# A change to a kernel

A Trainium2 kernel in raw Bass. Each change is traced through the code before it is run; then its result is given, and at the end why.

## The inputs

From the reference program:

~~~python
kernel_name = 'mk_conv_seq_d1_conv_nhwc128_r2_d59a15'
~~~

The reference program's inputs, by name, type and shape:

~~~text
x: float32 [32, 32, 32, 64]
L0_conv_ln1_g: float32 [64]
L0_conv_ln1_b: float32 [64]
L0_conv_qkv_w: float32 [64, 192]
L0_conv_qkv_b: float32 [192]
L0_conv_proj_w: float32 [64, 64]
L0_conv_proj_b: float32 [64]
L0_conv_rpb: float32 [225, 4]
L0_conv_ln2_g: float32 [64]
L0_conv_ln2_b: float32 [64]
L0_conv_fc1_w: float32 [64, 256]
L0_conv_fc1_b: float32 [256]
L0_conv_fc2_w: float32 [256, 64]
L0_conv_fc2_b: float32 [64]
~~~

## The kernel

This version passes the check below. Parts that the changes do not touch are left out, as marked.

~~~python
from contextlib import ExitStack
import numpy as np
import concourse.bass as bass
from concourse import mybir
F32 = mybir.dt.float32
ACT = mybir.ActivationFunctionType
ALU = mybir.AluOpType
AXX = mybir.AxisListType.X
P = 128
BATCH, SIDE, C = 32, 32, 64
WIN, SHIFT, HEADS = 8, 4, 4
HD = C // HEADS
N = WIN * WIN
FF = 4 * C
GI = P // SIDE
GROUPS = BATCH // GI
ROW = SIDE * C
PIECE = WIN * C
PIECES = ROW // PIECE
QUADS = (SIDE // WIN) * GI
BANK = 512
IMG = 4 * P
EPS = 1e-5
NEG = -1e9
def rel_pos_index():
    at = np.stack(np.meshgrid(np.arange(WIN), np.arange(WIN), indexing="ij")).reshape(2, -1)
    rel = (at[:, :, None] - at[:, None, :]).transpose(1, 2, 0) + (WIN - 1)
    return rel[..., 0] * (2 * WIN - 1) + rel[..., 1]
def shift_masks():
    region = np.zeros((SIDE, SIDE), np.int32)
    parts = (slice(0, -WIN), slice(-WIN, -SHIFT), slice(-SHIFT, None))
    for a, hs in enumerate(parts):
        for b, ws in enumerate(parts):
            region[hs, ws] = 3 * a + b
    k = SIDE // WIN
    win = region.reshape(k, WIN, k, WIN).transpose(0, 2, 1, 3).reshape(k, k, N)
    out = np.zeros((2, N, 2, 2, N), np.float32)
    for v, wi in enumerate((0, k - 1)):
        for wj in range(k):
            differ = win[wi, wj][:, None] != win[wi, wj][None, :]
            out[wj % 2, :, v, wj // 2, :] = np.where(differ, NEG, 0.0)
    return out.reshape(P, 2 * P)
TR_LAG, PV_LAG, TAIL = 2, 3, 5
LN_SLOTS = {"sum": (0, 0, 1, 1), "centre": (1, 2, 3, 4), "square": (3, 4, 5, 6),
            "square_sum": (4, 5, 6, 7), "rstd": (5, 6, 7, 8), "scale": (8, 9, 10, 11)}
def ln_pieces(stage, s):
    return [i for i, at in enumerate(LN_SLOTS[stage]) if at == s]
def group_slots(last):
    return range(QUADS + TAIL if last else QUADS)
def at_lag(g, s, lag, first, last):
    q = s - lag
    if (q < 0 and first) or q >= QUADS:
        return None
    return q % QUADS, QUADS * g + q + 1
def count_of(g, s, lag):
    return (QUADS // 2) * g + (s - lag) // 2 + 1
def bank_tasks(first, last):
    k = QUADS // GI
    tasks = [(0, "VT", 0), (0, "K", 1), (1, "Q", 1), (2, "V", 1), (3, "VT", 1),
             (k, "K", 2), (k + 1, "Q", 2), (k + 2, "V", 2), (k + 3, "VT", 2), (k + 3, "PROJ", 0),
             (2 * k, "K", 3), (2 * k, "Q", 3), (2 * k + 1, "V", 3), (2 * k + 3, "VT", 3),
             (2 * k + 3, "PROJ", 1), (3 * k + 3, "PROJ", 2)]
    if not first:
        tasks += [(3, "PROJ", -1), (4, "YT", 0), (5, "YT", 1), (6, "YT", 2), (6, "YT", 3)]
    if not last:
        tasks += [(2 * k + 2, "XT", 0), (2 * k + 3, "XT", 1), (3 * k, "XT", 2), (3 * k, "XT", 3),
                  (3 * k + 1, "K", GI), (3 * k + 2, "Q", GI), (3 * k + 3, "V", GI)]
    else:
        tasks += [(QUADS + 3, "PROJ", 3)] + [(QUADS + 4, "YT", 4 + j) for j in range(4)]
    return sorted(tasks, key=lambda task: task[0])
FIRST_TASKS = [("XT", 0), ("XT", 1), ("XT", 2), ("XT", 3), ("K", 0), ("Q", 0), ("V", 0)]
GROUP_FILLS = len(bank_tasks(False, False)) // 2
FIRST_FILLS = (len(FIRST_TASKS) + len(bank_tasks(True, False))) // 2
ALL_FILLS = FIRST_FILLS + (GROUPS - 2) * GROUP_FILLS + len(bank_tasks(False, True)) // 2
assert len(bank_tasks(False, False)) % 2 == len(bank_tasks(False, True)) % 2 == 0
assert (len(FIRST_TASKS) + len(bank_tasks(True, False))) % 2 == 0
def tasks_of(g, first, last):
    start = len(FIRST_TASKS) if first else 0
    before = 0 if first else FIRST_FILLS + GROUP_FILLS * (g - 1)
    return [(s, kind, i, (start + t) % 2, before + (start + t) // 2)
            for t, (s, kind, i) in enumerate(bank_tasks(first, last))]
def places(g, first, last):
    if first:
        found = {task: (t % 2, t // 2) for t, task in enumerate(FIRST_TASKS)}
    else:
        before = FIRST_FILLS + GROUP_FILLS * (g - 2)
        found = {(kind, i % GI): (t % 2, before + t // 2)
                 for t, (_, kind, i) in enumerate(bank_tasks(False, False)) if i == GI}
    return found | {(kind, i): (b, n) for _, kind, i, b, n in tasks_of(g, first, last)}
PARAM_COLUMNS = [("wqkv", 3 * P), ("gain", 2), ("shift", 2), ("bqkv", 3), ("bf1", 2), ("bproj", 1),
                 ("bf2", 1), ("rpb", HEADS * N), ("mask", 2 * P), ("wproj", P), ("w1", 4 * P),
                 ("w2", 2 * C)]
def build(nc, x_d, params_d, out_d):
    with ExitStack() as ctx:
        def sb(name, *shape):
            return ctx.enter_context(nc.sbuf_tensor(name, [P, *shape], F32))
        def sem(name):
            return ctx.enter_context(nc.semaphore(name))
        bank = [ctx.enter_context(nc.psum_tensor(f"bank{i}", [P, BANK], F32)) for i in range(8)]
        x = sb("x", GROUPS * ROW)
        xn = sb("xn", ROW)
        xT = sb("xT", GI * IMG)
        yT = sb("yT", GI * IMG)
        qT = [sb(f"qT{i}", IMG) for i in range(2)]
        kT = [sb(f"kT{i}", IMG) for i in range(2)]
        vT = [sb(f"vT{i}", IMG) for i in range(2)]
        kX = [sb(f"kX{i}", 2 * HEADS, IMG) for i in range(2)]
        vX = [sb(f"vX{i}", 4 * 2 * HEADS, 2 * HD) for i in range(2)]
        probs = [sb(f"probs{i}", BANK) for i in range(4)]
        probsT = [sb(f"probsT{i}", BANK) for i in range(2)]
        oT = [sb(f"oT{i}", IMG) for i in range(2)]
        rT = [sb(f"rT{i}", P) for i in range(2)]
        recip = [sb(f"recip{i}", P) for i in range(4)]
        negmax = [sb(f"negmax{i}", 8) for i in range(4)]
# ... lines 115 to 123 left out
        eps = sb("eps", SIDE)
        inverse = [sb(f"inverse{i}", 2 * HEADS) for i in range(4)]
        ident = sb("ident", P)
        bias = [sb(f"bias{i}", BANK) for i in range(2)]
        params = sb("params", sum(width for _, width in PARAM_COLUMNS))
        def param(name):
            at = 0
            for other, width in PARAM_COLUMNS:
                if other == name:
                    return params[:, at:at + width]
                at += width
        wraw = param("wqkv").rearrange("q (t o) -> q t o", t=3)
        w1raw = param("w1").rearrange("q (t o) -> q t o", t=4)
        w2 = param("w2").rearrange("q (t o) -> q t o", t=2)
        wproj, rpb, mask = param("wproj"), param("rpb"), param("mask")
        gain, shift, bqkv_raw, bf1_raw = (param(k) for k in ("gain", "shift", "bqkv", "bf1"))
        bproj, bf2 = param("bproj"), param("bf2")
        wqkv = sb("wqkv", 3, P)
        w1 = sb("w1", 4, P)
        bqkv = sb("bqkv", 3)
        bf1 = sb("bf1", 2)
        xT2 = [sb(f"xT2_{i}", BANK) for i in range(2)]
        hidden = [sb(f"hidden{i}", 4, BANK) for i in range(1)] + [kX[1][:, 0:4, :]]
# ... lines 147 to 149 left out
        outs = bank[4:6]
        work = bank[6:8]
        x_loaded, params_in = sem("x_loaded"), sem("params_in")
        pool_ready, zeroed = sem("pool_ready"), sem("zeroed")
        params_ready, bias_made = sem("params_ready"), sem("bias_made")
        scores_ready = [sem(f"scores_ready{i}") for i in range(2)]
        scores_taken = [sem(f"scores_taken{i}") for i in range(2)]
        negmax_ready = sem("negmax_ready")
        shifted = sem("shifted")
# ... lines 159 to 165 left out
        outs_taken = [sem(f"outs_taken{i}") for i in range(2)]
        work_ready = [sem(f"work_ready{i}") for i in range(2)]
        work_taken = [sem(f"work_taken{i}") for i in range(2)]
        kX_loaded = [sem(f"kX_loaded{i}") for i in range(2)]
# ... lines 170 to 176 left out
        COPIES = SIDE // WIN * 2
        KX_DMAS = 2 * HEADS
        S = GROUPS * PIECES
# ... lines 180 to 203 left out
            def group(g, first, last, load_ahead):
                for s, kind, i, b, before in tasks_of(g, first, last):
                    if kind == "K":
                        sp.wait_ge(work_taken[b], before + 1)
                        spread_keys(i % 2)
                        if i == 1 and load_ahead:
                            sp.wait_ge(x_loaded, 16 * COPIES * (g + 2))
                            load(g + 2)
# ... lines 212 to 222 left out
        def _(pool):
# ... lines 224 to 237 left out
            def rstd(n, u, cols):
                pool.wait_ge(ln_sq, u)
                nc.gpsimd.tensor_tensor(stat_var[:, cols], stat_sq[:, cols], eps[:, cols], ALU.add)\
                  .then_inc(ln_var, 1)
                pool.wait_ge(ln_var, n + 1)
                nc.gpsimd.tensor_tensor(stat_rstd[:, cols], stat_var[:, cols], minus_half[:, cols],
                                        ALU.pow).then_inc(ln_rstd, 1)
                pool.wait_ge(ln_rstd, n + 1)
# ... lines 246 to 248 left out
            def scale(j):
                chunk = xn[:, j * PIECE:(j + 1) * PIECE].rearrange("q (a f) -> q a f", f=C)
                r = stat_rstd[:, j * WIN:(j + 1) * WIN].unsqueeze(2).to_broadcast([P, WIN, C])
                nc.gpsimd.tensor_tensor(chunk, chunk, r, ALU.mult).then_inc(xn_ready, 1)
# ... lines 253 to 268 left out
            def chunk_cols(j):
                return slice(j * WIN, (j + 1) * WIN)
# ... lines 271 to 273 left out
                centre_piece(0, i)
            for j in range(PIECES):
                rstd(j, j + 1, chunk_cols(j))
            def group(g, first, last):
                for s in range(QUADS):
                    pool.wait_ge(negmax_ready, QUADS * g + s + 1)
                    top = negmax[s % 4][:, :].unsqueeze(2).to_broadcast([P, 8, N])
                    e = probs[s % 4][:, :].rearrange("q (a m) -> q a m", m=N)
                    nc.gpsimd.tensor_tensor(e, e, top, ALU.add).then_inc(shifted, 1)
                    u = PIECES * (g + 1)
                    for i in ln_pieces("centre", s):
                        if last:
                            if i < 3:
                                centre2(i, i)
                            continue
                        if i == 0:
                            mean(g + 1, u + PIECES, every)
                        centre_piece(g + 1, i)
                    for j in ln_pieces("rstd", s):
                        if not last:
                            rstd(u + j, u + j + 1, chunk_cols(j))
                        elif j == 0:
                            rstd(u, u + 1, chunk_cols(0))
                    for j in ln_pieces("scale", s):
                        if not last or j == 0:
                            scale(j)
            group(0, True, False)
            with pool.Fori(1, GROUPS - 1) as g:
                group(g, False, False)
            group(GROUPS - 1, False, True)
            def scale2(s, r):
                rstd(S + s, S + s + 1, chunk_cols(r))
                scale(r)
# ... lines 307 to 316 left out
        def _(dve):
            def row_sum(src, cols, n, u):
                if not isinstance(n, int) or n:
                    dve.wait_ge(ln_mean, n)
                nc.vector.tensor_reduce(stat_sum[:, cols], src.rearrange("q (a f) -> q a f", f=C), AXX,
                                        ALU.add, negate=True).then_inc(ln_sum, 1)
            def square_sum(j, r, u):
                dve.wait_ge(ln_squares, u + 1)
                nc.vector.tensor_reduce(stat_sq[:, r * WIN:(r + 1) * WIN],
                                        squares[j % 2][:, :].rearrange("q (a f) -> q a f", f=C),
                                        AXX, ALU.add).then_inc(ln_sq, 1)
# ... lines 328 to 343 left out
            for v in range(2):
# ... lines 345 to 348 left out
                nc.vector.tensor_tensor(bias[v][:, :].rearrange("q (h p m) -> q h p m", h=HEADS, p=2),
                                        r, m, ALU.add).then_inc(bias_made, 1)
            for j in range(PIECES):
                square_sum(j, j, j)
            for j in range(PIECES):
                dve.wait_ge(ln_rstd, j + 1)
                chunk = xn[:, j * PIECE:(j + 1) * PIECE].rearrange("q (a f) -> q a f", f=C)
                r = stat_rstd[:, j * WIN:(j + 1) * WIN].unsqueeze(2).to_broadcast([P, WIN, C])
                nc.vector.tensor_tensor(chunk, chunk, r, ALU.mult).then_inc(xn_ready, 1)
            dve.wait_ge(bias_made, 2)
            def sum2(s, r):
                row_sum(x[:, bass.ds(s * PIECE, PIECE)], slice(r * WIN, (r + 1) * WIN),
                        GROUPS + (s - 3 if not isinstance(s, int) or s > 3 else 0), S + s)
            def group(g, first, last):
                tasks = tasks_of(g, first, last)
                for s in group_slots(last):
                    if s < QUADS:
# ... lines 366 to 375 left out
                    if at := at_lag(g, s, 1, first, last):
                        q, n = at
                        dve.wait_ge(probs_ready, n)
                        nc.vector.tensor_reduce(rowsum[q % 4][:, :],
                                                probs[q % 4][:, :].rearrange("q (a m) -> q a m", m=N),
                                                AXX, ALU.add).then_inc(sum_ready, 1)
                    if at := at_lag(g, s, PV_LAG, first, last):
                        q, n = at
                        b = q % 2
                        dve.wait_ge(rT_copied[b], count_of(g, s, PV_LAG))
                        nc.vector.tensor_tensor(oT[q // 4 % 2][:, q % 4 * P:(q % 4 + 1) * P],
                                                outs[b][:, 0:P], rT[b][:, :], ALU.mult)\
                          .then_inc(outs_taken[b], 1)
                    if at := at_lag(g, s, 1, first, last):
                        q, n = at
                        dve.wait_ge(sum_ready, n)
                        nc.vector.reciprocal(inverse[q % 4][:, :], rowsum[q % 4][:, :])\
                          .then_inc(inverse_ready, 1)
# ... lines 394 to 403 left out
                        if not last or j < 2:
                            square_sum(j, j, PIECES * (g + 1) + j)
                    for ts, kind, j, b, fill in tasks:
                        if ts != s or kind != "YT":
                            continue
                        dve.wait_ge(work_ready[b], fill + 1)
                        G = g if j >= 4 else g - 1
                        j %= 4
# ... lines 412 to 420 left out
                        for p, col in ((0, 2 * WIN), (1, 0)):
                            dst = x[:, bass.ds(G * ROW + col * C, SHIFT * C)]\
                                .rearrange("q (c f) -> q c f", f=C)
                            done = nc.vector.tensor_tensor(dst, src[:, :, p, :], dst, ALU.add)
                        done.then_inc(work_taken[b], 1)
            group(0, True, False)
            with dve.Fori(1, GROUPS - 1) as g:
                group(g, False, False)
            group(GROUPS - 1, False, True)
            for b in range(2):
                dve.wait_ge(work_taken[b], ALL_FILLS)
            def step(s, x_in, copy, add):
                if copy:
                    dve.wait_ge(xT2_ready, s + 2)
                    nc.vector.tensor_copy(xT2[(s + 1) % 2 if isinstance(s, int) else x_in][:, :],
                                          bank[0][:, :]).then_inc(xT2_copied, 1)
                if add:
                    dve.wait_ge(y2_ready, s - 1)
                    dst = x[:, bass.ds((s - 2) * PIECE, PIECE)]
                    nc.vector.tensor_tensor(dst, bank[6][:, :], dst, ALU.add).then_inc(out_ready, 1)
# ... lines 441 to 454 left out
        def _(act):
            def square(j, r, u, centred_u):
                act.wait_ge(ln_centred, centred_u)
                if not isinstance(u, int) or u >= 2:
                    act.wait_ge(ln_sq, u - 1)
                nc.scalar.activation(squares[j % 2][:, :], xn[:, r * PIECE:(r + 1) * PIECE], ACT.Square,
                                     scale=float(C) ** -0.5).then_inc(ln_squares, 1)
            def take(kind, i, b, fill):
                act.wait_ge(work_ready[b], fill + 1)
                src, par = work[b], i % 2
                if kind == "XT":
                    p, c0 = i // 2, i % 2 * 4
                    dst = xT[:, :].rearrange("q (i p r c) -> q p c i r", p=2, r=WIN, c=WIN)
                    done = nc.scalar.activation(
                        dst[:, p, c0:c0 + 4],
                        src[:, :].rearrange("q (c i r) -> q c i r", c=4, r=WIN), ACT.Copy)
                elif kind == "Q":
                    done = nc.scalar.activation(qT[par][:, :], src[:, :], ACT.Identity,
                                                bias=bqkv[:, 0:1], scale=float(HD) ** -0.5)
                elif kind == "K":
                    done = nc.scalar.activation(kT[par][:, :], src[:, :], ACT.Identity,
                                                bias=bqkv[:, 1:2])
                elif kind == "V":
                    done = nc.scalar.activation(vT[par][:, :], src[:, :], ACT.Identity,
                                                bias=bqkv[:, 2:3])
                elif kind == "VT":
                    for p in range(2):
                        half = slice(N * p, N * (p + 1))
                        done = nc.scalar.activation(
                            vX[par][half, :, HD * p:HD * (p + 1)],
                            src[half, :].rearrange("q (a d) -> q a d", d=HD), ACT.Copy)
                elif kind == "PROJ":
                    for w in range(2):
                        dst = yT[:, :].rearrange("q (w c i y r) -> q w i y r c", w=2, c=WIN, i=GI,
                                                 y=SIDE // WIN)
                        done = nc.scalar.activation(
                            dst[:, w, i],
                            src[:, :].rearrange("q (y w r c) -> q w y r c", y=SIDE // WIN, w=2,
                                                r=WIN)[:, w],
                            ACT.Identity, bias=bproj[:, 0:1])
                done.then_inc(work_taken[b], 1)
            act.wait_ge(params_in, 16)
            act.wait_ge(params_ready, 2)
            scale = float(HD) ** -0.5
            nc.scalar.activation(bqkv[:, 1:3], bank[0][:, 1:3], ACT.Copy).then_inc(params_ready, 1)
            nc.scalar.activation(bqkv[:, 0:1], bank[0][:, 0:1], ACT.Copy, scale=scale)\
              .then_inc(params_ready, 1)
            nc.scalar.activation(bf1[:, :], bank[0][:, 3:5], ACT.Copy).then_inc(params_ready, 1)
            for j in range(PIECES):
                square(j, j, j, PIECES if j == 3 else j + 2)
            for t, (kind, i) in enumerate(FIRST_TASKS):
                take(kind, i, t % 2, t // 2)
            def square2(s, r):
                square(r, r, S + s, S + s + 1)
            def group(g, first, last):
                tasks = tasks_of(g, first, last)
                for s in group_slots(last):
                    for ts, kind, i, b, fill in tasks:
                        if ts == s and kind not in ("YT", "PROJ"):
                            take(kind, i, b, fill)
                    if at := at_lag(g, s, 1, first, last):
                        q, n = at
                        act.wait_ge(shifted, n)
                        nc.scalar.activation(probs[q % 4][:, :], probs[q % 4][:, :], ACT.Exp)\
                          .then_inc(probs_ready, 1)
                    if at := at_lag(g, s, TR_LAG, first, last):
                        q, n = at
                        b = q % 2
                        act.wait_ge(trans_ready[b], count_of(g, s, TR_LAG))
                        nc.scalar.activation(probsT[b][:, :], trans[b][:, :], ACT.Copy)\
                          .then_inc(trans_copied[b], 1)
                        act.wait_ge(inverse_ready, n)
                        nc.scalar.activation(recip[q % 4][:, :].rearrange("q (a d) -> q a d", d=HD),
                                             inverse[q % 4][:, :].unsqueeze(2)
                                             .to_broadcast([P, 2 * HEADS, HD]), ACT.Copy)\
                          .then_inc(recip_ready, 1)
                    if at := at_lag(g, s, PV_LAG, first, last):
                        b = at[0] % 2
                        act.wait_ge(outs_ready[b], count_of(g, s, PV_LAG))
                        nc.scalar.activation(rT[b][:, :], outs[b][:, P:2 * P], ACT.Copy)\
                          .then_inc(rT_copied[b], 1)
                    for ts, kind, i, b, fill in tasks:
                        if ts == s and kind == "PROJ":
                            take(kind, i % GI, b, fill)
                    for j in ln_pieces("square", s):
                        if last:
                            if j < 2:
                                square2(j, j)
                            continue
                        square(j, j, PIECES * (g + 1) + j,
                               PIECES * (g + 1) + (PIECES if j == 3 else j + 2))
            group(0, True, False)
            with act.Fori(1, GROUPS - 1) as g:
                group(g, False, False)
            group(GROUPS - 1, False, True)
            def step(s, par, hid, copy):
                if hid:
                    for j in range(4):
                        act.wait_ge(fc1_ready, 4 * s + j + 1)
                        nc.scalar.activation(hidden[par][:, j, :], bank[1 + j][:, :],
                                             ACT.Gelu_apprx_tanh, bias=bf1[:, j % 2:j % 2 + 1])\
                          .then_inc(gelu_done, 1)
                if copy:
                    act.wait_ge(fc2_ready, s)
                    nc.scalar.activation(y2T[1 - par][:, :], bank[5][:, :], ACT.Identity,
                                         bias=bf2[:, 0:1]).then_inc(y2T_copied, 1)
# ... lines 561 to 573 left out
        def _(pe):
            def mm(out, lhsT, rhs, start=True, stop=True):
                return nc.tensor.matmul(out, lhsT, rhs, start=start, stop=stop)
            def fill(kind, i, b, before):
                if not isinstance(before, int) or before:
                    pe.wait_ge(work_taken[b], before)
                par, out = i % 2, work[b]
                if kind == "XT":
                    for k in range(4):
                        jj = 4 * i + k
                        done = nc.tensor.transpose(out[:, k * P:(k + 1) * P],
                                                   xn[:, jj * P:(jj + 1) * P], ident[:, :])
                elif kind in ("Q", "K", "V"):
                    done = mm(out[:, :], wqkv[:, "QKV".index(kind), :],
                              xT[:, i % GI * IMG:(i % GI + 1) * IMG])
                elif kind == "VT":
                    for k in range(4):
                        done = nc.tensor.transpose(out[:, k * P:(k + 1) * P],
                                                   vT[par][:, k * P:(k + 1) * P], ident[:, :])
                elif kind == "PROJ":
                    done = mm(out[:, :], wproj[:, :], oT[par][:, :])
                elif kind == "YT":
                    for k in range(4):
                        jj = 4 * (i % 4) + k
                        done = nc.tensor.transpose(out[:, k * P:(k + 1) * P],
                                                   yT[:, jj * P:(jj + 1) * P], ident[:, :])
                done.then_inc(work_ready[b], 1)
            pe.wait_ge(params_in, 16)
            pe.wait_ge(pool_ready, 2)
# ... lines 603 to 605 left out
            for t in range(2):
                mm(bank[0][:, 3 + t:4 + t], w1raw[:, t, :], shift[:, 1:2], stop=False)
                done = mm(bank[0][:, 3 + t:4 + t], ident[:, :], bf1_raw[:, t:t + 1], start=False)
            done.then_inc(params_ready, 1)
            pe.wait_ge(params_ready, 5)
            for t, (kind, i) in enumerate(FIRST_TASKS):
                if kind == "K":
                    pe.wait_ge(work_taken[1], t // 2)
                if kind == "XT":
                    pe.wait_ge(xn_ready, i + 1)
                fill(kind, i, t % 2, t // 2)
            pe.wait_ge(zeroed, 2)
            def group(g, first, last):
                tasks = tasks_of(g, first, last)
                place = places(g, first, last)
                def copied(kind, i):
                    b, before = place[kind, i]
                    pe.wait_ge(work_taken[b], before + 1)
                for s in group_slots(last):
                    if s < QUADS:
                        image, wi = divmod(s, 4)
                        par, b, before = image % 2, s % 2, (QUADS // 2) * g + s // 2
                        if wi == 0:
                            pe.wait_ge(kX_loaded[par], 16 * KX_DMAS * (2 * g + image // 2 + 1))
                            copied("Q", image)
                        pe.wait_ge(scores_taken[b], before + 1)
                        for p in range(2):
                            at = wi * P + p * N
                            for w in range(2):
                                out = scores[b][w * N:(w + 1) * N, :]\
                                    .rearrange("q (h p m) -> q p h m", h=HEADS, p=2)[:, p]
                                done = mm(out, qT[par][:, at:at + N],
                                          kX[par][:, HEADS * w:HEADS * (w + 1), at:at + N])
                        done.then_inc(scores_ready[b], 1)
                    for ts, kind, i, b, before in tasks:
                        if ts != s or kind in ("YT", "PROJ"):
                            continue
                        if kind == "VT":
                            copied("V", i)
                        if kind == "K" and i == GI:
                            copied("XT", 2)
                            copied("XT", 3)
                        if kind == "XT":
                            pe.wait_ge(xn_ready, PIECES * (g + 1) + i + 1)
                        fill(kind, i, b, before)
                    if at := at_lag(g, s, TR_LAG, first, last):
# ... lines 652 to 658 left out
                    if at := at_lag(g, s, PV_LAG, first, last):
                        q, n = at
                        image, wi = divmod(q, 4)
                        b, count = q % 2, count_of(g, s, PV_LAG)
                        if wi == 0:
                            copied("VT", image)
                        pe.wait_ge(trans_copied[b], count)
                        pe.wait_ge(outs_taken[b], count)
                        for w in range(2):
                            for h in range(HEADS):
# ... lines 669 to 672 left out
                        nc.tensor.transpose(outs[b][:, P:2 * P], recip[q % 4][:, :], ident[:, :])\
                          .then_inc(outs_ready[b], 1)
                    for ts, kind, i, b, before in tasks:
                        if ts != s or kind not in ("YT", "PROJ"):
                            continue
                        if kind == "PROJ":
                            pe.wait_ge(outs_taken[0], (QUADS // 2) * g + 2 * i + 3)
                            pe.wait_ge(outs_taken[1], (QUADS // 2) * g + 2 * i + 3)
                        elif i % 4 == 0:
                            copied("PROJ", -1 if i == 0 else GI - 1)
                        fill(kind, i, b, before)
            group(0, True, False)
            with pe.Fori(1, GROUPS - 1) as g:
                group(g, False, False)
            group(GROUPS - 1, False, True)
            for b in range(2):
                pe.wait_ge(scores_taken[b], S * 2 + 1)
                pe.wait_ge(trans_copied[b], S * 2)
                pe.wait_ge(outs_taken[b], S * 2 + 1)
                pe.wait_ge(work_taken[b], ALL_FILLS)
            def step(s, par, chunk, f1, xt, f2, y):
                if f1:
                    pe.wait_ge(xT2_copied, s + 1)
# ... lines 696 to 733 left out
def pack_params(ln1_g, ln1_b, qkv_w, qkv_b, proj_w, proj_b, rpb, ln2_g, ln2_b, fc1_w, fc1_b, fc2_w,
                fc2_b):
    def twice(a):
        return np.concatenate([a, a])
    wqkv = np.zeros((2, C, 3, 2, C), np.float32)
    w1 = np.zeros((2, C, 2, 2, P), np.float32)
    wproj = np.zeros((HEADS, 2, HD, 2, C), np.float32)
# ... lines 741 to 744 left out
    columns = {
        "wqkv": wqkv.reshape(P, 3 * P), "w1": w1.reshape(P, 4 * P), "wproj": wproj.reshape(P, P),
        "w2": fc2_w.reshape(2, P, C).transpose(1, 0, 2).reshape(P, 2 * C),
        "gain": twice(np.stack([ln1_g, ln2_g], 1)), "shift": twice(np.stack([ln1_b, ln2_b], 1)),
        "bqkv": twice(qkv_b.reshape(3, C).T), "bf1": fc1_b.reshape(2, P).T,
        "bproj": twice(proj_b[:, None]), "bf2": twice(fc2_b[:, None]),
        "rpb": twice(rpb[rel_pos_index()].transpose(0, 2, 1).reshape(N, HEADS * N)),
        "mask": shift_masks(),
    }
    return np.ascontiguousarray(np.concatenate([columns[name] for name, _ in PARAM_COLUMNS], 1))
def kernel(**inputs):
# ... lines 756 to 761 left out
    x_d = nc.dram_tensor("in_x", x.shape, F32, kind="ExternalInput").ap()
    params_d = nc.dram_tensor("in_params", params.shape, F32, kind="ExternalInput").ap()
    out_d = nc.dram_tensor("out", x.shape, F32, kind="ExternalOutput").ap()
# ... lines 765 to 768 left out
~~~

## The check

Each version is built for the chip and then run in the instruction-level simulator with its race detector on. The run must end, and the outputs must be finite and agree with the reference within bounds. A version can fail by a data race, a semaphore race, a deadlock, NaN or inf, wrong values, a read of memory that it has not written, or a refusal by the build. The simulator fills memory that was never written with NaN and refuses most reads of bytes that still belong to an earlier tile.

## Change 1, to the kernel above

~~~diff
--- before.py
+++ after.py
@@ -40,7 +40,7 @@
             differ = win[wi, wj][:, None] != win[wi, wj][None, :]
             out[wj % 2, :, v, wj // 2, :] = np.where(differ, NEG, 0.0)
     return out.reshape(P, 2 * P)
-TR_LAG, PV_LAG, TAIL = 2, 3, 5
+TR_LAG, PV_LAG, TAIL = 2, 3, 4
 LN_SLOTS = {"sum": (0, 0, 1, 1), "centre": (1, 2, 3, 4), "square": (3, 4, 5, 6),
             "square_sum": (4, 5, 6, 7), "rstd": (5, 6, 7, 8), "scale": (8, 9, 10, 11)}
 def ln_pieces(stage, s):
@@ -56,40 +56,43 @@
     return (QUADS // 2) * g + (s - lag) // 2 + 1
 def bank_tasks(first, last):
     k = QUADS // GI
-    tasks = [(0, "VT", 0), (0, "K", 1), (1, "Q", 1), (2, "V", 1), (3, "VT", 1),
-             (k, "K", 2), (k + 1, "Q", 2), (k + 2, "V", 2), (k + 3, "VT", 2), (k + 3, "PROJ", 0),
-             (2 * k, "K", 3), (2 * k, "Q", 3), (2 * k + 1, "V", 3), (2 * k + 3, "VT", 3),
-             (2 * k + 3, "PROJ", 1), (3 * k + 3, "PROJ", 2)]
+    tasks = [(0, "K", 1), (1, "Q", 1), (3, "V", 1), (k, "K", 2), (k + 1, "Q", 2), (k + 3, "V", 2),
+             (2 * k, "K", 3), (2 * k, "Q", 3), (2 * k + 3, "V", 3)]
     if not first:
-        tasks += [(3, "PROJ", -1), (4, "YT", 0), (5, "YT", 1), (6, "YT", 2), (6, "YT", 3)]
+        tasks += [(PV_LAG + j, "Y", j) for j in range(4)]
     if not last:
         tasks += [(2 * k + 2, "XT", 0), (2 * k + 3, "XT", 1), (3 * k, "XT", 2), (3 * k, "XT", 3),
                   (3 * k + 1, "K", GI), (3 * k + 2, "Q", GI), (3 * k + 3, "V", GI)]
     else:
-        tasks += [(QUADS + 3, "PROJ", 3)] + [(QUADS + 4, "YT", 4 + j) for j in range(4)]
+        tasks += [(QUADS + 3, "Y", 4 + j) for j in range(4)]
     return sorted(tasks, key=lambda task: task[0])
 FIRST_TASKS = [("XT", 0), ("XT", 1), ("XT", 2), ("XT", 3), ("K", 0), ("Q", 0), ("V", 0)]
-GROUP_FILLS = len(bank_tasks(False, False)) // 2
-FIRST_FILLS = (len(FIRST_TASKS) + len(bank_tasks(True, False))) // 2
-ALL_FILLS = FIRST_FILLS + (GROUPS - 2) * GROUP_FILLS + len(bank_tasks(False, True)) // 2
-assert len(bank_tasks(False, False)) % 2 == len(bank_tasks(False, True)) % 2 == 0
-assert (len(FIRST_TASKS) + len(bank_tasks(True, False))) % 2 == 0
+GROUP_TASKS = len(bank_tasks(False, False))
+BEFORE_GROUP_1 = len(FIRST_TASKS) + len(bank_tasks(True, False))
+ALL_TASKS = BEFORE_GROUP_1 + (GROUPS - 2) * GROUP_TASKS + len(bank_tasks(False, True))
+assert GROUP_TASKS % 2 == 0
+def place(task, groups=0):
+    return task % 2, GROUP_TASKS // 2 * groups + task // 2
 def tasks_of(g, first, last):
-    start = len(FIRST_TASKS) if first else 0
-    before = 0 if first else FIRST_FILLS + GROUP_FILLS * (g - 1)
-    return [(s, kind, i, (start + t) % 2, before + (start + t) // 2)
+    start, groups = (len(FIRST_TASKS), 0) if first else (BEFORE_GROUP_1, g - 1)
+    return [(s, kind, i, *place(start + t, groups))
             for t, (s, kind, i) in enumerate(bank_tasks(first, last))]
 def places(g, first, last):
     if first:
-        found = {task: (t % 2, t // 2) for t, task in enumerate(FIRST_TASKS)}
+        found = {task: place(t) for t, task in enumerate(FIRST_TASKS)}
     else:
-        before = FIRST_FILLS + GROUP_FILLS * (g - 2)
-        found = {(kind, i % GI): (t % 2, before + t // 2)
+        found = {(kind, i % GI): place(BEFORE_GROUP_1 - GROUP_TASKS + t, g - 1)
                  for t, (_, kind, i) in enumerate(bank_tasks(False, False)) if i == GI}
     return found | {(kind, i): (b, n) for _, kind, i, b, n in tasks_of(g, first, last)}
-PARAM_COLUMNS = [("wqkv", 3 * P), ("gain", 2), ("shift", 2), ("bqkv", 3), ("bf1", 2), ("bproj", 1),
+def over_groups(engine, group):
+    group(0, 0, True, False)
+    with engine.Fori(0, GROUPS // 2 - 1) as k:
+        for par in (1, 0):
+            group(2 * k + 2 - par, par, False, False)
+    group(GROUPS - 1, 1, False, True)
+PARAM_COLUMNS = [("wqkv", 3 * P), ("gain", 2), ("shift", 2), ("bqkv", 3), ("bf1", 2), ("bproj", C),
                  ("bf2", 1), ("rpb", HEADS * N), ("mask", 2 * P), ("wproj", P), ("w1", 4 * P),
-                 ("w2", 2 * C)]
+                 ("w2", 2 * C), ("proj", C)]
 def build(nc, x_d, params_d, out_d):
     with ExitStack() as ctx:
         def sb(name, *shape):
@@ -100,15 +103,13 @@
         x = sb("x", GROUPS * ROW)
         xn = sb("xn", ROW)
         xT = sb("xT", GI * IMG)
-        yT = sb("yT", GI * IMG)
         qT = [sb(f"qT{i}", IMG) for i in range(2)]
         kT = [sb(f"kT{i}", IMG) for i in range(2)]
-        vT = [sb(f"vT{i}", IMG) for i in range(2)]
         kX = [sb(f"kX{i}", 2 * HEADS, IMG) for i in range(2)]
         vX = [sb(f"vX{i}", 4 * 2 * HEADS, 2 * HD) for i in range(2)]
         probs = [sb(f"probs{i}", BANK) for i in range(4)]
         probsT = [sb(f"probsT{i}", BANK) for i in range(2)]
-        oT = [sb(f"oT{i}", IMG) for i in range(2)]
+        oT = [sb(f"oT{i}", GI * IMG) for i in range(2)]
         rT = [sb(f"rT{i}", P) for i in range(2)]
         recip = [sb(f"recip{i}", P) for i in range(4)]
         negmax = [sb(f"negmax{i}", 8) for i in range(4)]
@@ -124,6 +125,8 @@
         eps = sb("eps", SIDE)
         inverse = [sb(f"inverse{i}", 2 * HEADS) for i in range(4)]
         ident = sb("ident", P)
+        v_bias = sb("v_bias", P)
+        y_bias = sb("y_bias", C)
         bias = [sb(f"bias{i}", BANK) for i in range(2)]
         params = sb("params", sum(width for _, width in PARAM_COLUMNS))
         def param(name):
@@ -137,10 +140,10 @@
         w2 = param("w2").rearrange("q (t o) -> q t o", t=2)
         wproj, rpb, mask = param("wproj"), param("rpb"), param("mask")
         gain, shift, bqkv_raw, bf1_raw = (param(k) for k in ("gain", "shift", "bqkv", "bf1"))
-        bproj, bf2 = param("bproj"), param("bf2")
+        bproj, bf2, proj = param("bproj"), param("bf2"), param("proj")
         wqkv = sb("wqkv", 3, P)
         w1 = sb("w1", 4, P)
-        bqkv = sb("bqkv", 3)
+        bqkv = sb("bqkv", 2)
         bf1 = sb("bf1", 2)
         xT2 = [sb(f"xT2_{i}", BANK) for i in range(2)]
         hidden = [sb(f"hidden{i}", 4, BANK) for i in range(1)] + [kX[1][:, 0:4, :]]
@@ -152,6 +155,7 @@
         x_loaded, params_in = sem("x_loaded"), sem("params_in")
         pool_ready, zeroed = sem("pool_ready"), sem("zeroed")
         params_ready, bias_made = sem("params_ready"), sem("bias_made")
+        y_bias_summed, y_bias_made = sem("y_bias_summed"), sem("y_bias_made")
         scores_ready = [sem(f"scores_ready{i}") for i in range(2)]
         scores_taken = [sem(f"scores_taken{i}") for i in range(2)]
         negmax_ready = sem("negmax_ready")
@@ -274,8 +278,16 @@
                 centre_piece(0, i)
             for j in range(PIECES):
                 rstd(j, j + 1, chunk_cols(j))
-            def group(g, first, last):
+            def add_y_bias(g, i):
+                piece = x[:, bass.ds(g * ROW + i * PIECE, PIECE)].rearrange("q (a f) -> q a f", f=C)
+                nc.gpsimd.tensor_tensor(piece, piece, y_bias[:, :].unsqueeze(1)
+                                        .to_broadcast([P, WIN, C]), ALU.add)
+            def group(g, par, first, last):
                 for s in range(QUADS):
+                    if s >= QUADS - PIECES:
+                        if first and s == QUADS - PIECES:
+                            pool.wait_ge(y_bias_made, 1)
+                        add_y_bias(g, s - (QUADS - PIECES))
                     pool.wait_ge(negmax_ready, QUADS * g + s + 1)
                     top = negmax[s % 4][:, :].unsqueeze(2).to_broadcast([P, 8, N])
                     e = probs[s % 4][:, :].rearrange("q (a m) -> q a m", m=N)
@@ -297,10 +309,7 @@
                     for j in ln_pieces("scale", s):
                         if not last or j == 0:
                             scale(j)
-            group(0, True, False)
-            with pool.Fori(1, GROUPS - 1) as g:
-                group(g, False, False)
-            group(GROUPS - 1, False, True)
+            over_groups(pool, group)
             def scale2(s, r):
                 rstd(S + s, S + s + 1, chunk_cols(r))
                 scale(r)
@@ -350,6 +359,9 @@
                                         r, m, ALU.add).then_inc(bias_made, 1)
             for j in range(PIECES):
                 square_sum(j, j, j)
+            dve.wait_ge(y_bias_summed, 1)
+            nc.vector.tensor_tensor(y_bias[:, :], outs[1][:, 0:C], bproj[:, :], ALU.add)\
+              .then_inc(y_bias_made, 1)
             for j in range(PIECES):
                 dve.wait_ge(ln_rstd, j + 1)
                 chunk = xn[:, j * PIECE:(j + 1) * PIECE].rearrange("q (a f) -> q a f", f=C)
@@ -359,7 +371,7 @@
             def sum2(s, r):
                 row_sum(x[:, bass.ds(s * PIECE, PIECE)], slice(r * WIN, (r + 1) * WIN),
                         GROUPS + (s - 3 if not isinstance(s, int) or s > 3 else 0), S + s)
-            def group(g, first, last):
+            def group(g, par, first, last):
                 tasks = tasks_of(g, first, last)
                 for s in group_slots(last):
                     if s < QUADS:
@@ -383,8 +395,12 @@
                         q, n = at
                         b = q % 2
                         dve.wait_ge(rT_copied[b], count_of(g, s, PV_LAG))
-                        nc.vector.tensor_tensor(oT[q // 4 % 2][:, q % 4 * P:(q % 4 + 1) * P],
-                                                outs[b][:, 0:P], rT[b][:, :], ALU.mult)\
+                        own = par if s < QUADS + PV_LAG and q == s - PV_LAG else 1 - par
+                        dst = oT[own][:, :].rearrange("q (w c i y r) -> q i y w r c", w=2, c=WIN,
+                                                      i=GI, y=SIDE // WIN)[:, q // 4, q % 4]
+                        o, r = (t[:, 0:P].rearrange("q (w r c) -> q w r c", w=2, r=WIN)
+                                for t in (outs[b], rT[b]))
+                        nc.vector.tensor_tensor(dst, o, r, ALU.mult)\
                           .then_inc(outs_taken[b], 1)
                     if at := at_lag(g, s, 1, first, last):
                         q, n = at
@@ -404,7 +420,7 @@
                         if not last or j < 2:
                             square_sum(j, j, PIECES * (g + 1) + j)
                     for ts, kind, j, b, fill in tasks:
-                        if ts != s or kind != "YT":
+                        if ts != s or kind != "Y":
                             continue
                         dve.wait_ge(work_ready[b], fill + 1)
                         G = g if j >= 4 else g - 1
@@ -423,12 +439,9 @@
                                 .rearrange("q (c f) -> q c f", f=C)
                             done = nc.vector.tensor_tensor(dst, src[:, :, p, :], dst, ALU.add)
                         done.then_inc(work_taken[b], 1)
-            group(0, True, False)
-            with dve.Fori(1, GROUPS - 1) as g:
-                group(g, False, False)
-            group(GROUPS - 1, False, True)
+            over_groups(dve, group)
             for b in range(2):
-                dve.wait_ge(work_taken[b], ALL_FILLS)
+                dve.wait_ge(work_taken[b], (ALL_TASKS + 1 - b) // 2)
             def step(s, x_in, copy, add):
                 if copy:
                     dve.wait_ge(xT2_ready, s + 2)
@@ -475,28 +488,18 @@
                     done = nc.scalar.activation(kT[par][:, :], src[:, :], ACT.Identity,
                                                 bias=bqkv[:, 1:2])
                 elif kind == "V":
-                    done = nc.scalar.activation(vT[par][:, :], src[:, :], ACT.Identity,
-                                                bias=bqkv[:, 2:3])
-                elif kind == "VT":
                     for p in range(2):
                         half = slice(N * p, N * (p + 1))
                         done = nc.scalar.activation(
                             vX[par][half, :, HD * p:HD * (p + 1)],
                             src[half, :].rearrange("q (a d) -> q a d", d=HD), ACT.Copy)
-                elif kind == "PROJ":
-                    for w in range(2):
-                        dst = yT[:, :].rearrange("q (w c i y r) -> q w i y r c", w=2, c=WIN, i=GI,
-                                                 y=SIDE // WIN)
-                        done = nc.scalar.activation(
-                            dst[:, w, i],
-                            src[:, :].rearrange("q (y w r c) -> q w y r c", y=SIDE // WIN, w=2,
-                                                r=WIN)[:, w],
-                            ACT.Identity, bias=bproj[:, 0:1])
                 done.then_inc(work_taken[b], 1)
             act.wait_ge(params_in, 16)
             act.wait_ge(params_ready, 2)
             scale = float(HD) ** -0.5
-            nc.scalar.activation(bqkv[:, 1:3], bank[0][:, 1:3], ACT.Copy).then_inc(params_ready, 1)
+            nc.scalar.activation(bqkv[:, 1:2], bank[0][:, 1:2], ACT.Copy).then_inc(params_ready, 1)
+            nc.scalar.activation(v_bias[:, :], bank[0][:, 2:3].to_broadcast([P, P]), ACT.Copy)\
+              .then_inc(params_ready, 1)
             nc.scalar.activation(bqkv[:, 0:1], bank[0][:, 0:1], ACT.Copy, scale=scale)\
               .then_inc(params_ready, 1)
             nc.scalar.activation(bf1[:, :], bank[0][:, 3:5], ACT.Copy).then_inc(params_ready, 1)
@@ -506,11 +509,11 @@
                 take(kind, i, t % 2, t // 2)
             def square2(s, r):
                 square(r, r, S + s, S + s + 1)
-            def group(g, first, last):
+            def group(g, par, first, last):
                 tasks = tasks_of(g, first, last)
                 for s in group_slots(last):
                     for ts, kind, i, b, fill in tasks:
-                        if ts == s and kind not in ("YT", "PROJ"):
+                        if ts == s and kind != "Y":
                             take(kind, i, b, fill)
                     if at := at_lag(g, s, 1, first, last):
                         q, n = at
@@ -533,9 +536,6 @@
                         act.wait_ge(outs_ready[b], count_of(g, s, PV_LAG))
                         nc.scalar.activation(rT[b][:, :], outs[b][:, P:2 * P], ACT.Copy)\
                           .then_inc(rT_copied[b], 1)
-                    for ts, kind, i, b, fill in tasks:
-                        if ts == s and kind == "PROJ":
-                            take(kind, i % GI, b, fill)
                     for j in ln_pieces("square", s):
                         if last:
                             if j < 2:
@@ -543,10 +543,7 @@
                             continue
                         square(j, j, PIECES * (g + 1) + j,
                                PIECES * (g + 1) + (PIECES if j == 3 else j + 2))
-            group(0, True, False)
-            with act.Fori(1, GROUPS - 1) as g:
-                group(g, False, False)
-            group(GROUPS - 1, False, True)
+            over_groups(act, group)
             def step(s, par, hid, copy):
                 if hid:
                     for j in range(4):
@@ -574,29 +571,27 @@
         def _(pe):
             def mm(out, lhsT, rhs, start=True, stop=True):
                 return nc.tensor.matmul(out, lhsT, rhs, start=start, stop=stop)
-            def fill(kind, i, b, before):
+            def fill(kind, i, b, before, group_par=0):
                 if not isinstance(before, int) or before:
                     pe.wait_ge(work_taken[b], before)
-                par, out = i % 2, work[b]
+                out = work[b]
                 if kind == "XT":
                     for k in range(4):
                         jj = 4 * i + k
                         done = nc.tensor.transpose(out[:, k * P:(k + 1) * P],
                                                    xn[:, jj * P:(jj + 1) * P], ident[:, :])
-                elif kind in ("Q", "K", "V"):
+                elif kind in ("Q", "K"):
                     done = mm(out[:, :], wqkv[:, "QKV".index(kind), :],
                               xT[:, i % GI * IMG:(i % GI + 1) * IMG])
-                elif kind == "VT":
+                elif kind == "V":
                     for k in range(4):
-                        done = nc.tensor.transpose(out[:, k * P:(k + 1) * P],
-                                                   vT[par][:, k * P:(k + 1) * P], ident[:, :])
-                elif kind == "PROJ":
-                    done = mm(out[:, :], wproj[:, :], oT[par][:, :])
-                elif kind == "YT":
+                        at = i % GI * IMG + k * P
+                        done = mm(out[:, k * P:(k + 1) * P], xT[:, at:at + P], wqkv[:, 2, :])
+                elif kind == "Y":
                     for k in range(4):
                         jj = 4 * (i % 4) + k
-                        done = nc.tensor.transpose(out[:, k * P:(k + 1) * P],
-                                                   yT[:, jj * P:(jj + 1) * P], ident[:, :])
+                        done = mm(out[:, k * P:(k + 1) * P], oT[group_par][:, jj * P:(jj + 1) * P],
+                                  wproj[:, :])
                 done.then_inc(work_ready[b], 1)
             pe.wait_ge(params_in, 16)
             pe.wait_ge(pool_ready, 2)
@@ -607,7 +602,8 @@
                 mm(bank[0][:, 3 + t:4 + t], w1raw[:, t, :], shift[:, 1:2], stop=False)
                 done = mm(bank[0][:, 3 + t:4 + t], ident[:, :], bf1_raw[:, t:t + 1], start=False)
             done.then_inc(params_ready, 1)
-            pe.wait_ge(params_ready, 5)
+            pe.wait_ge(params_ready, 6)
+            mm(outs[1][:, 0:C], v_bias[:, :], proj[:, :]).then_inc(y_bias_summed, 1)
             for t, (kind, i) in enumerate(FIRST_TASKS):
                 if kind == "K":
                     pe.wait_ge(work_taken[1], t // 2)
@@ -615,18 +611,19 @@
                     pe.wait_ge(xn_ready, i + 1)
                 fill(kind, i, t % 2, t // 2)
             pe.wait_ge(zeroed, 2)
-            def group(g, first, last):
+            pe.wait_ge(y_bias_made, 1)
+            def group(g, par, first, last):
                 tasks = tasks_of(g, first, last)
-                place = places(g, first, last)
+                at_place = places(g, first, last)
                 def copied(kind, i):
-                    b, before = place[kind, i]
+                    b, before = at_place[kind, i]
                     pe.wait_ge(work_taken[b], before + 1)
                 for s in group_slots(last):
                     if s < QUADS:
                         image, wi = divmod(s, 4)
-                        par, b, before = image % 2, s % 2, (QUADS // 2) * g + s // 2
+                        two, b, before = image % 2, s % 2, (QUADS // 2) * g + s // 2
                         if wi == 0:
-                            pe.wait_ge(kX_loaded[par], 16 * KX_DMAS * (2 * g + image // 2 + 1))
+                            pe.wait_ge(kX_loaded[two], 16 * KX_DMAS * (2 * g + image // 2 + 1))
                             copied("Q", image)
                         pe.wait_ge(scores_taken[b], before + 1)
                         for p in range(2):
@@ -634,14 +631,12 @@
                             for w in range(2):
                                 out = scores[b][w * N:(w + 1) * N, :]\
                                     .rearrange("q (h p m) -> q p h m", h=HEADS, p=2)[:, p]
-                                done = mm(out, qT[par][:, at:at + N],
-                                          kX[par][:, HEADS * w:HEADS * (w + 1), at:at + N])
+                                done = mm(out, qT[two][:, at:at + N],
+                                          kX[two][:, HEADS * w:HEADS * (w + 1), at:at + N])
                         done.then_inc(scores_ready[b], 1)
                     for ts, kind, i, b, before in tasks:
-                        if ts != s or kind in ("YT", "PROJ"):
+                        if ts != s or kind == "Y":
                             continue
-                        if kind == "VT":
-                            copied("V", i)
                         if kind == "K" and i == GI:
                             copied("XT", 2)
                             copied("XT", 3)
@@ -661,7 +656,7 @@
                         image, wi = divmod(q, 4)
                         b, count = q % 2, count_of(g, s, PV_LAG)
                         if wi == 0:
-                            copied("VT", image)
+                            copied("V", image)
                         pe.wait_ge(trans_copied[b], count)
                         pe.wait_ge(outs_taken[b], count)
                         for w in range(2):
@@ -673,23 +668,18 @@
                         nc.tensor.transpose(outs[b][:, P:2 * P], recip[q % 4][:, :], ident[:, :])\
                           .then_inc(outs_ready[b], 1)
                     for ts, kind, i, b, before in tasks:
-                        if ts != s or kind not in ("YT", "PROJ"):
+                        if ts != s or kind != "Y":
                             continue
-                        if kind == "PROJ":
-                            pe.wait_ge(outs_taken[0], (QUADS // 2) * g + 2 * i + 3)
-                            pe.wait_ge(outs_taken[1], (QUADS // 2) * g + 2 * i + 3)
-                        elif i % 4 == 0:
-                            copied("PROJ", -1 if i == 0 else GI - 1)
-                        fill(kind, i, b, before)
-            group(0, True, False)
-            with pe.Fori(1, GROUPS - 1) as g:
-                group(g, False, False)
-            group(GROUPS - 1, False, True)
+                        if i % 4 == 0:
+                            for o in range(2):
+                                pe.wait_ge(outs_taken[o], (QUADS // 2) * (g + i // 4) + 1)
+                        fill(kind, i, b, before, par if i >= 4 else 1 - par)
+            over_groups(pe, group)
             for b in range(2):
                 pe.wait_ge(scores_taken[b], S * 2 + 1)
                 pe.wait_ge(trans_copied[b], S * 2)
                 pe.wait_ge(outs_taken[b], S * 2 + 1)
-                pe.wait_ge(work_taken[b], ALL_FILLS)
+                pe.wait_ge(work_taken[b], (ALL_TASKS + 1 - b) // 2)
             def step(s, par, chunk, f1, xt, f2, y):
                 if f1:
                     pe.wait_ge(xT2_copied, s + 1)
@@ -747,9 +737,9 @@
         "w2": fc2_w.reshape(2, P, C).transpose(1, 0, 2).reshape(P, 2 * C),
         "gain": twice(np.stack([ln1_g, ln2_g], 1)), "shift": twice(np.stack([ln1_b, ln2_b], 1)),
         "bqkv": twice(qkv_b.reshape(3, C).T), "bf1": fc1_b.reshape(2, P).T,
-        "bproj": twice(proj_b[:, None]), "bf2": twice(fc2_b[:, None]),
+        "bproj": np.tile(proj_b, (P, 1)), "bf2": twice(fc2_b[:, None]),
         "rpb": twice(rpb[rel_pos_index()].transpose(0, 2, 1).reshape(N, HEADS * N)),
-        "mask": shift_masks(),
+        "mask": shift_masks(), "proj": np.concatenate([proj_w, np.zeros((C, C), np.float32)]),
     }
     return np.ascontiguousarray(np.concatenate([columns[name] for name, _ in PARAM_COLUMNS], 1))
 def kernel(**inputs):
~~~

### Trace

**Step 1. Hunks in order.**
- TAIL goes from 5 to 4, so the last group has slots 0..19.
- `bank_tasks`: VT, PROJ and YT go; V moves to slots 3, k+3 and 2k+3; Y tasks come in at 3..6, or at QUADS+3 in the last group.
- Fill counting (`place`, `tasks_of`, `places`), `over_groups`, and wider `bproj` plus new `proj` columns.
- Buffers: yT and vT removed, oT grown to GI*IMG, v_bias and y_bias added, bqkv narrowed to 2.
- Semaphores y_bias_summed and y_bias_made are added.
- Pool: `add_y_bias` on x at slots 12..15.
- DVE: y_bias from outs[1], oT written in the yT layout, Y in place of YT.
- ACT: V copies straight to vX, v_bias is made, PROJ is gone.
- PE: V is computed token-major, Y multiplies oT by wproj, params_ready is awaited at 6, and one extra matmul goes into outs[1].
- `pack_params`: bproj tiled, proj padded with zeros.

**Step 2. Counts.** QUADS = 16, GROUPS = 8, k = 4. The first group has 9+7 = 16 tasks, a middle group 9+4+7 = 20, the last 9+4+4 = 17. BEFORE_GROUP_1 = 7+16 = 23 and ALL_TASKS = 23+120+17 = 160, so each bank ends at 80 and `(ALL_TASKS + 1 - b) // 2` gives 80 for both. Group 1's first task is number 23: bank 1, 11 fills before, which is right. `places` for g=1 starts from 3+t. The first group lacks four Y tasks, all earlier than the tasks with i == GI, so its numbers 7+(t-4) agree. The counts close.

**Step 3. Group parity.** `over_groups` runs 0, then (1,2), (3,4), (5,6), then 7 with par 1. `own` is par when q == s-3, otherwise 1-par. DVE rewrites oT[par] from slot 3 of group g. The preceding reads of that buffer are Y fills in group g-1 at slots 3..6, and DVE has waited for their `work_ready` in its own Y branch. Y with i<4 waits for outs_taken at 8g+1, consistent with the final `S * 2 + 1` = 65. Closed.

**Step 4. oT layout.** The destination view "q (w c i y r) -> q i y w r c" at [q//4, q%4] leaves w, r, c. This is the mapping the removed PROJ copy used. Y computes oT.T @ wproj, formerly the transpose of wproj.T @ oT. The tensor_tensor has one full-width PSUM input and rT in SBUF, with three free dims like the existing bias addition. Closed.

**Step 5. Biases.** ACT makes four increments instead of three, and PE waits for 6 instead of 5. v_bias repeats bank[0] column 2, and proj has zeros in its lower half, so the matmul gives the V bias through the projection once. DVE adds bproj. PE waits `y_bias_made` before outs is reused. Whether an omitted line touches outs[1] earlier cannot be seen. Closed as far as printed.

**Step 6. Does add_y_bias race with DVE's Y?** The Pool addition at slots 12..15 precedes that slot's `shifted` increment on Pool. Each core takes its instructions in order, and completion needs all cores, so `shifted` covers the addition. ACT waits for it, then DVE waits probs_ready before Y at slot 3 of the next group. Closed.

**Step 7. Is vX[0] written before it is zeroed?** V 0 now precedes `pe.wait_ge(zeroed, 2)`. The zeroing lines are left out. Pool lines before its printed rstd loop would be ordered through ln_rstd, xn_ready, XT and work_ready; DVE lines before its scale loop would be ordered through xn_ready. No fault is shown here. The later vX reuse is sound: V2 fills at slot 7 after image 0's PV at 3..6, and V3 at 11 after image 1's PV at 7..10.

**Step 8. Is xT still intact when the moved V tasks read it?** V formerly read xT at slots 2, 6 and 9. Now V 3 is at `(2 * k + 3, "V", 3)`, slot 11, while `(2 * k + 2, "XT", 0)` remains at slot 10. V for image 3 reads `xT[:, at:at + P]` with at = 1536+128k, columns 1536..2047. ACT's XT writes `xT[:, :].rearrange("q (i p r c) -> q p c i r", ...)`, taking `dst[:, p, c0:c0 + 4]`. With p=2, r=8, c=8 the i axis has 16 entries, four per image. XT 0 therefore writes p=0, c=0..3 for i=12..15 as well, which lies in image 3's columns. xT has one copy. The overlap is real.

**Step 9. Does anything order them in group 0?** The order in slots 8..11 is K3, Q3, XT0, V3, XT1, on alternating banks. With start 7, sorted task positions are K1 0, Q1 1, V1 2, K2 3, Q2 4, V2 5, K3 6, Q3 7, XT0 8, V3 9. XT0 is number 15 (bank 1, before 7); V3 is number 16 (bank 0, before 8). V3 waits `work_taken[0] >= 8`, which ends with Q3, number 14. It does not wait for XT0's take on bank 1.

Other PE waits between the XT0 fill and V3 need checking. At slot 10, PV q=7 waits a trans copy that ACT issues in slot 9; its outs_taken count covers q=5. At slot 11, scores wait for the bank used at slot 9. The slot 10 TR lines are partly omitted, but TR for q=8 concerns the Exp issued at ACT slot 9. None of the printed waits covers ACT's XT0 write of slot 10.

In the other direction, ACT's take of XT0 waits only `work_ready[1] >= 8`, raised by the XT0 transposes, which PE issues before V3. So ACT may overwrite xT while PE's V3 matmuls read it. The Trainium skill's architecture overview states that engines run in parallel and synchronise only through semaphores, so issue position gives no order here. Were XT0 forced first, V3 would take next-group rows; no printed wait puts V3 first.

**Step 10. Remaining places.** V1 at slot 3 and V2 at slot 7 precede XT0. V 4 at slot 15 follows K 4, which waits for XT 2 and 3, with XT 0 and 1 taken earlier on the same banks. In slot 19 the four Y fills alternate banks and DVE drains them; no cycle appears. The SBUF exchange is 16 KiB for 16 KiB, plus little more than 1 KiB of small additions.

**Step 11. Forecast.** The reachable fault is the move of V 3 behind XT 0: PE reads xT columns of image 3 while ACT writes them, unordered, already in group 0 and again in every group but the last. The race detector should report it before the output comparison; wrong values are the consequence if it were missed.

Verdict before the run: it fails with a data race (chance of passing: 4 in 100).

### Result

The version failed with a data race.

~~~text
RaceCondition: Single-core race (core 0)
READ(xT) without proper synchronization with prior op WRITE(xT) which is Activation instruction #63, but this READ is only synchronized with Activation instructions through #61.
Prior Instruction I-2523 : ACT Activation wait:S[work_ready1]>=8 out=[dt.float32@xT_set:[[2048, 128], [1, 4], [128, 16], [8, 8]]] in=[dt.float32@bank7_set:[[512, 128], [1, 512]], 0, 1, 0] func=ActivationFunctionType.Copy  update:S[work_taken1]++1
Current Instruction I-3803 :  PE Matmult wait:S[work_taken0]>=8 out=[dt.float32@bank6_set:[[512, 128], [1, 128]]] in=[dt.float32@wqkv_set+256:[[384, 128], [1, 128]], dt.float32@xT_set+1536:[[2048, 128], [1, 128]]] start_tensor_calc=True stop_tensor_calc=True tile_size=(128, 128) tile_position=(0, 0) 
~~~

## Trying a fix

Steps 8 and 9 found this: I-2523 is XT 0's take, ACT #63, and I-3803 is V 3's matmul at `xT_set+1536`, whose `work_taken0` wait covers ACT only through #61. XT 0 must follow V 3; V 3 cannot move earlier, because image 1's PV reads vX[1] through slot 10.

~~~diff
--- before.py
+++ after.py
@@ -62,5 +62,5 @@
         tasks += [(PV_LAG + j, "Y", j) for j in range(4)]
     if not last:
-        tasks += [(2 * k + 2, "XT", 0), (2 * k + 3, "XT", 1), (3 * k, "XT", 2), (3 * k, "XT", 3),
+        tasks += [(2 * k + 3, "XT", 0), (2 * k + 3, "XT", 1), (3 * k, "XT", 2), (3 * k, "XT", 3),
                   (3 * k + 1, "K", GI), (3 * k + 2, "Q", GI), (3 * k + 3, "V", GI)]
     else:
~~~

The stable sort puts V 3 before XT 0 and XT 1 in slot 11. ACT's V 3 take waits for the V 3 matmuls, so its later XT 0 write follows their reads. Task counts stay the same, and V 3 and XT 0 merely exchange banks. XT 1's fill now waits for V 3's take in the same slot; nothing printed closes a cycle. The remaining risk is a hidden fault in later groups or a left-out line. Chance of passing: 85 in 100.

The patched version passed the check.

The pass confirms the cause: with V 3 ahead of XT 0 in the stable order, the race is gone, and the hidden fault that the try still reckoned with did not show. One clause of the try is false: the `work_taken0` wait covers ACT only through Q 3's take, which is #54 when the printed ACT instructions are counted with XT 0's take as #63. The #61 of the message is what all of PE's waits up to V 3 cover; by the same count it is slot 9's copy into `recip`, which PE transposes in slot 10. XT 0's take lies past both. The patch cures the fault and adds no wait. It moves XT 0's fill to slot 11, one slot later than it stood before and after the change, and takes back nothing of the change. The patched version was not run on a chip. No other printed place needs mending.

## Why change 1 failed

The deciding rule is the one the trace takes from the Trainium skill's architecture overview: engines run in parallel, and only semaphores order one engine against another. In the kernel before the change, V 3 stood at slot 9, ahead of XT 0 on both engines, so ACT had waited for V 3's matmuls before it overwrote `xT`. A chip would be harmed by the failing version: V 3 can read the next group's rows (not run).

The trace in hindsight. The forecast was right. Steps 8 and 9 decided it: the stride over image 3's columns, then the waits on different banks.

Steps 5 and 7 rested partly on left-out lines about earlier use of `outs[1]` and the zeroing of `vX`. The patched version keeps those lines, so its pass settles both for the check. No second fault showed.

To carry over. When a task that reads a shared buffer is moved later in a schedule, find the next task that overwrites that buffer, map the columns that each touches, and check that program order and waits together still put the read before the overwrite. Semaphores kept per bank need care, because a wait on one bank need not cover a task on the other.
